# A change to a kernel

A Trainium2 kernel in raw Bass. Each change is traced through the code before it is run; then its result is given, and at the end why.

## The inputs

From the reference program:

~~~python
kernel_name = 'mk_metaformer_d2_conv_nchw96_r2_6967a9'
~~~

The reference program's inputs, by name, type and shape:

~~~text
x: float32 [4, 48, 64, 64]
L0_conv_in_w: float32 [96, 48]
L0_conv_in_b: float32 [96]
L0_conv_dw_w: float32 [96, 1, 3, 3]
L0_conv_dw_b: float32 [96]
L0_conv_x_proj_weight: float32 [4, 5, 96]
L0_conv_dt_projs_weight: float32 [4, 96, 3]
L0_conv_dt_projs_bias: float32 [4, 96]
L0_conv_A_logs: float32 [384, 1]
L0_conv_Ds: float32 [384]
L0_conv_ln_w: float32 [96]
L0_conv_ln_b: float32 [96]
L0_conv_out_w: float32 [48, 96]
L0_conv_out_b: float32 [48]
L0_ffn_W1: float32 [192, 48]
L0_ffn_b1: float32 [192]
L0_ffn_W2: float32 [48, 192]
L0_ffn_b2: float32 [48]
L1_conv_in_proj_w: float32 [192, 48]
L1_conv_conv2d_w: float32 [96, 1, 3, 3]
L1_conv_m_in_proj_w: float32 [192, 96]
L1_conv_m_conv1d_w: float32 [96, 1, 3]
L1_conv_m_conv1d_b: float32 [96]
L1_conv_m_x_proj_w: float32 [38, 96]
L1_conv_m_dt_proj_w: float32 [96, 6]
L1_conv_m_dt_proj_b: float32 [96]
L1_conv_m_A_log: float32 [96, 16]
L1_conv_m_D: float32 [96]
L1_conv_m_out_proj_w: float32 [96, 96]
L1_conv_out_proj_w: float32 [48, 96]
L1_ffn_W1: float32 [192, 48]
L1_ffn_b1: float32 [192]
L1_ffn_W2: float32 [48, 192]
L1_ffn_b2: float32 [48]
~~~

## The kernel

This version passes the check below. Parts that the changes do not touch are left out, as marked.

~~~python
from contextlib import ExitStack
import concourse.bass as bass
from concourse import mybir
F32 = mybir.dt.float32
BF16 = mybir.dt.bfloat16
F16 = mybir.dt.float16
F8 = mybir.dt.float8e5
ALU = mybir.AluOpType
ACT = mybir.ActivationFunctionType
B, C, H, W = 4, 48, 64, 64
T = H * W
DI = 96
K4 = 4
# ... lines 14 to 16 left out
P = 128
J = DI // 32
ROWS = 8
CH = ROWS * W
NCH = T // CH
TC = 1024
NTC = T // TC
EPS5, EPS6 = 0, 1
HID = 4 * C
CIN = 113
# ... lines 27 to 30 left out
LEAD = 4
def done(i):
    return i + 1 + LEAD
def freed(i, slots=2):
    return i + 1 - slots + LEAD
# ... lines 36 to 38 left out
def lead(eng, *sems):
    for sem in sems:
        eng.sem_inc(sem, LEAD)
# ... lines 42 to 50 left out
    def sem(self, name):
        handle = self.nc.alloc_semaphore(name=name)
        self.sems.append(handle)
        return handle
class Weights:
    def __init__(self, nc, m, D, G, ps):
        self.nc, self.D, self.G = nc, D, G
# ... lines 58 to 70 left out
        self.consts, self.loaded, self.filled, self.bias_mm, self.cast, self.made, self.split, self.alog_exp, self.stored = (
            m.sem(f"w_{n}") for n in ("consts", "loaded", "filled", "bias_mm", "cast", "made", "split", "alog_exp", "stored"))
        self.first = [(G[k][:], D[k]) for k in ("cmat", "omat", "eps")]
# ... lines 74 to 82 left out
    def act_load(self, act):
        for dst, src in self.loads:
            act.dma_start(dst, src).then_inc(self.loaded, 16)
    def act_alog(self, act):
        act.wait_ge(self.loaded, 16 * len(self.loads))
        self.nc.scalar.activation(self.G["a1"][:], self.alog1[:], ACT.Exp).then_inc(self.alog_exp, 1)
    def sp_first(self, sp):
        for dst, src in self.first:
            sp.dma_start(dst, src).then_inc(self.consts, 16)
    def sp_store(self, sp):
# ... lines 93 to 99 left out
        for i in range(3):
            sp.dma_start(self.D["dtw0"][i], self.dt_parts[i][:]).then_inc(self.stored, 16)
        sp.wait_ge(self.stored, 16 * 6)
        sp.nop(nofuse=True)
# ... lines 104 to 121 left out
    def dve_make(self, dve):
        nc, G, made, cast = self.nc, self.G, self.made, self.cast
        dve.wait_ge(self.loaded, 16 * len(self.loads))
        for i in range(2):
            nc.vector.tensor_tensor(G[f"conv{i}"][:], bcast(self.in_w[i][:], 3), self.dw[i][:], ALU.mult).then_inc(made, 1)
        for j in range(J):
            nc.vector.tensor_scalar(G["out0"][:, j], self.out0[:, j], self.lnw[:, j:j + 1], None, ALU.mult).then_inc(made, 1)
        dve.wait_ge(self.bias_mm, 1)
        nc.vector.tensor_tensor(G["out0_bias"][:], self.ps, self.outb[:], ALU.add).then_inc(made, 1)
# ... lines 131 to 140 left out
        nc.vector.tensor_scalar(G["a1"][:], G["a1"][:], -1.0, None, ALU.mult).then_inc(made, 1)
class Norm:
# ... lines 143 to 159 left out
    def act_rstd(self, act, i, s):
# ... lines 161 to 164 left out
        self.nc.scalar.activation(self.rs[s][:], self.rs[s][:], ACT.Exp, scale=-0.5).then_inc(self.rstd, 1)
# ... lines 166 to 173 left out
class Ffn:
# ... lines 175 to 182 left out
        self.x_ready, self.biased, self.hid8, self.out_mm, self.out16, self.outb, self.done = (
            m.sem(f"f{layer}_{x}") for x in ("x_ready", "biased", "hid8", "out_mm", "out16", "outb", "done"))
# ... lines 185 to 192 left out
        pe.nop(nofuse=True)
# ... lines 194 to 209 left out
    def dve_hidden(self, dve, i, s):
# ... lines 211 to 213 left out
        for half in range(2):
            self.nc.vector.tensor_scalar(h[:, :, half, :], h[:, :, half, :], b1[:, half:half + 1], 0.0,
                                         ALU.add, ALU.max).then_inc(self.biased, 1)
        dve.wait_ge(self.biased, 2 * i + 2)
        dve.nop(nofuse=True)
        self.nc.vector.tensor_copy(self.h8[s][:], self.h16[s][:], saturate=False).then_inc(self.hid8, 1)
    def pe_out(self, pe, i, s):
        w2 = self.G[f"w2_{self.layer}"]
        pe.wait_ge(self.hid8, i + 1)
        pe.nop(nofuse=True)
# ... lines 224 to 231 left out
    def dve_out(self, dve, i, s, x):
        b2 = self.G[f"b2_{self.layer}"]
        dve.wait_ge(self.out16, i + 1)
        self.nc.vector.tensor_scalar(self.o16[s][:], self.o16[s][:], b2[:, 0:1], None, ALU.add).then_inc(self.outb, 1)
        dve.wait_ge(self.outb, i + 1)
        self.nc.vector.tensor_tensor(x, x, self.o16[s][:], ALU.add).then_inc(self.done, 1)
def tokens(i, size=CH):
    return bass.ds(i * size, size)
def load_x(sp, tile, src, i, sem, size=CH):
    for bl in range(2):
        sp.dma_start(tile[64 * bl:64 * bl + C, :, :], src[bl::2, :, tokens(i, size)].rearrange("p c t -> c p t")).then_inc(sem, 16)
def store_x(sp, dst, tile, i, sem, size=CH):
    for bl in range(2):
        sp.dma_start(dst[bl::2, :, tokens(i, size)].rearrange("p c t -> c p t"), tile[64 * bl:64 * bl + C, :, :]).then_inc(sem, 16)
def store_xn(sp, xpad, tile, i, sem, size=CH):
    rows = size // W
    for bl in range(2):
        sp.dma_start(xpad[bl::2, 0:C, bass.ds(i * rows + 1, rows), :].rearrange("p c r w -> c p (r w)"),
                     tile[64 * bl:64 * bl + C, :, :]).then_inc(sem, 16)
def load_dense(sp, tile, src, i, sem, size=CH):
    sp.dma_start(tile, src[:, :, tokens(i, size)].rearrange("b d t -> d b t")).then_inc(sem, 16)
def store_dense(sp, dst, tile, i, sem, size=CH):
    sp.dma_start(dst[:, :, tokens(i, size)].rearrange("b d t -> d b t"), tile[:]).then_inc(sem, 16)
def load_pack(sp, tile, src, i, sem, size=CH):
    sp.dma_start(tile[:], src[:, :, tokens(i, size)].rearrange("j p t -> p j t")).then_inc(sem, 16)
def store_pack(sp, dst, tile, i, sem, size=CH):
    sp.dma_start(dst[:, :, tokens(i, size)].rearrange("j p t -> p j t"), tile[:]).then_inc(sem, 16)
def load_unpacked(sp, tile, src, i, sem, size=CH):
    for j in range(J):
        sp.dma_start(tile[32 * j:32 * j + 32, :, :],
                     src[j, :, tokens(i, size)].rearrange("(b d) t -> d b t", b=B)).then_inc(sem, 16)
def store_unpacked(sp, dst, tile, i, sem, size=CH):
# ... lines 264 to 266 left out
def in_flight(eng, *stages, slots=SLOTS, chunks=NCS):
    def steps(i0, first, exists):
        for c in first:
# ... lines 270 to 272 left out
    steps(0, range(-slots, 0), lambda i: i >= 0)
    with eng.Fori(0, chunks // slots - 1) as turn:
        steps(slots * turn, range(slots), lambda i: True)
    steps(chunks - slots, range(slots), lambda i: i < slots)
def stages_of(chain, slots=SLOTS, **stages):
    turn = sum(chain.values()) / slots
    start, place = 0, {"load": (slots, 0.5 * turn)}
    for name, length in chain.items():
        place[name] = (slots - 1 - int(start // turn), start % turn)
        start += length
    return [(place[name][0], stage) for name, stage in sorted(stages.items(), key=lambda item: place[item[0]][1])]
def norm_phase(nc, D, G, sems):
    with ExitStack() as scope:
# ... lines 286 to 290 left out
        loaded, stored = ([m.sem(f"n_{n}{s}") for s in range(SLOTS)] for n in ("loaded", "stored"))
# ... lines 292 to 301 left out
        def _(sp):
            weights.sp_first(sp)
            sp.wait_ge(zeroed, SLOTS)
            for s in range(SLOTS):
                sp.sem_inc(stored[s], 32)
            def load(sp, i, s):
                sp.wait_ge(norm.centred, freed(i, SLOTS))
                sp.nop(nofuse=True)
                load_x(sp, x[s], D["x"], i, loaded[s], CS)
            def store(sp, i, s):
                sp.wait_ge(ready, done(i))
                sp.nop(nofuse=True)
                store_xn(sp, D["xpad"], xn[s], i, stored[s], CS)
            in_flight(sp, *stages_of(chain, load=load, store=store))
            weights.sp_store(sp)
            for s in range(SLOTS):
                sp.wait_ge(stored[s], (NCS // SLOTS + 1) * 32)
                sp.nop(nofuse=True)
        @block.tensor
        def _(pe):
            lead(pe, norm.centred)
            pe.wait_ge(weights.consts, 16 * len(weights.first))
            def centre(pe, i, s):
                pe.wait_ge(loaded[s], dma_done(i, s, 32, SLOTS))
                pe.wait_ge(ready, freed(i, SLOTS))
# ... lines 327 to 331 left out
        def _(act):
            act.preload_act_table_set(LOG_EXP_SET)
            weights.act_load(act)
            act.wait_ge(weights.consts, 16 * len(weights.first))
# ... lines 336 to 345 left out
def chunk_pairs(eng, step):
    with eng.Fori(0, NCH // 2 - 1) as pair:
# ... lines 348 to 353 left out
def over_pairs(eng, n, back, step):
    def run(i0, parts, first=False, last=False):
        for mth in parts:
            def at(d):
                c, part = divmod(mth + d, n)
                return None if first and c < 0 or last and c >= 2 else (i0 + c, c % 2, part)
            step(at)
    run(0, range(back), first=True)
    with eng.Fori(0, NCH // 2 - 1) as pair:
        run(2 * pair, range(back, 2 * n + back))
    run(NCH - 2, range(back, 2 * n + back), last=True)
# ... lines 365 to 370 left out
class Conv:
# ... lines 372 to 381 left out
    def products(self, pe, s, b, u):
        r = b % 2
        pe.wait_ge(self.low_out, freed(u))
        self.nc.tensor.matmul(self.q1[r][:], self.inner[:], self.cv[s][0:C + 1, b, 2 * W:2 * W + CH],
                              start=True, stop=True).then_inc(self.inner_mm, 1)
        pe.wait_ge(self.tapped, freed(u))
        out = self.q[r][:].rearrange("d (r w) -> d r w", w=W)
        src = self.cv[s][0:CIN, b, 0:CH].rearrange("c (r w) -> c r w", w=W)
        for tap in (1, 0, 2):
            o, i = COLUMNS[tap]
            last = self.nc.tensor.matmul(out[:, :, o], self.pairs[:, tap, :], src[:, :, i], start=(tap == 1), stop=(tap == 2))
        last.then_inc(self.pair_mm, 1)
    def copy_low(self, act, b, u):
        act.wait_ge(self.inner_mm, done(u))
        act.wait_ge(self.tapped, freed(u))
        self.nc.scalar.activation(self.low[b % 2][:], self.q1[b % 2][:], ACT.Identity).then_inc(self.low_out, 1)
    def add_taps(self, dve, b, u):
# ... lines 399 to 402 left out
        for k, tap in enumerate((1, 0, 2)):
            o, i = COLUMNS[tap]
            if k:
                dve.wait_ge(self.tap, 2 * u + k + LEAD)
            before = acc if k else q
            self.nc.vector.scalar_tensor_tensor(acc[:, :, o], low[:, :, i], self.taps[:, tap:tap + 1], before[:, :, o],
                                                ALU.mult, ALU.add).then_inc(self.tap if k < 2 else self.tapped, 1)
COLUMNS = ((slice(1, W), slice(0, W - 1)), (slice(0, W), slice(0, W)), (slice(0, W - 1), slice(1, W)))
def load_conv(sp, cv, xpad, i, sem):
    sp.dma_start(cv[0:C + 1, :, :],
                 xpad[:, :, bass.ds(i * ROWS, ROWS + 2), :].rearrange("b c r w -> c b (r w)")).then_inc(sem, 16)
    sp.dma_start(cv[64:64 + C + 1, :, 0:CH],
                 xpad[:, :, bass.ds(i * ROWS + 1, ROWS), :].rearrange("b c r w -> c b (r w)")).then_inc(sem, 16)
def conv0_phase(nc, D, G, sems):
    with ExitStack() as scope:
# ... lines 418 to 425 left out
        loaded, stored = ([m.sem(f"a_{n}{s}") for s in range(2)] for n in ("loaded", "stored"))
# ... lines 427 to 434 left out
        def _(sp):
            sp.wait_ge(zeroed, 2)
            for s in range(2):
                sp.sem_inc(stored[s], nst)
                load_conv(sp, cv[s], D["xpad"], s, loaded[s])
            def step(i, s, more):
                if more:
                    sp.wait_ge(conv.pair_mm, done(B * i + B - 1))
                    sp.nop(nofuse=True)
                    load_conv(sp, cv[s], D["xpad"], i + 2, loaded[s])
                sp.wait_ge(act_z, done(B * i + B - 1))
                sp.nop(nofuse=True)
                store_unpacked(sp, D["z0"], z[s], i, stored[s])
                sp.wait_ge(lo, done(i))
                sp.nop(nofuse=True)
                for name, rows in (("dt0", slice(0, B * K4 * R0)), ("bc0", slice(64, DI))):
                    sp.dma_start(D[name][:, :, tokens(i)].rearrange("a r t -> r a t"), bc[s][rows]).then_inc(stored[s], 16)
            chunk_pairs(sp, step)
            for s in range(2):
                sp.wait_ge(stored[s], (NCH // 2 + 1) * nst)
                sp.nop(nofuse=True)
        @block.tensor
        def _(pe):
# ... lines 458 to 463 left out
            def project(i, s, b):
                if b == 0:
                    pe.wait_ge(left, freed(i))
# ... lines 467 to 486 left out
            def split_mid(i, s, b):
                if b == B - 1:
                    act.wait_ge(left, done(i))
                    nc.scalar.activation(bc[s][:, 1, :], rest[s][:], ACT.Identity).then_inc(mid, 1)
            over_pairs(act, B, 4, take((0, low), (1, silu), (3, split_hi), (4, split_mid)))
        @block.vector
        def _(dve):
            conv.lead_dve(dve)
            lead(dve, left, lo)
            def taps(i, s, b):
                dve.wait_ge(act_z, freed(B * i + b))
                conv.add_taps(dve, b, B * i + b)
            def split_left(i, s, b):
                if b == B - 1:
                    dve.wait_ge(hi, done(i))
                    nc.vector.tensor_tensor(rest[s][:], q[s][:], bc[s][:, 0, :], ALU.subtract).then_inc(left, 1)
            def split_lo(i, s, b):
                if b == B - 1:
                    dve.wait_ge(mid, done(i))
                    nc.vector.tensor_tensor(bc[s][:, 2, :], rest[s][:], bc[s][:, 1, :], ALU.subtract).then_inc(lo, 1)
            over_pairs(dve, B, 4, take((0, taps), (3, split_left), (4, split_lo)))
X_PARTS, W_PARTS = (0, 0, 0, 1, 1, 2), (0, 1, 2, 0, 1, 0)
DTR = B * R0
BIAS_ROW = DTR * len(X_PARTS)
def scan0_phase(nc, D, G, sems):
    with ExitStack() as scope:
        m = Mem(nc, scope, sems)
        z, yrow, ycol = (m.sb(f"b_{n}", [P, T]) for n in ("z", "yrow", "ycol"))
        dtx = [m.sb(f"b_dt{k}", [BIAS_ROW + 3, T], BF16) for k in range(K4)]
        bcx = m.sb("b_bc", [DI, T], BF16)
        wdt = m.sb("b_wdt", [BIAS_ROW + 3, K4, P], BF16)
        a0 = m.sb("b_a", [P, K4])
        ds = m.sb("b_ds", [P, K4])
        dsum = m.sb("b_dsum", [P, 1])
        sp_l, dl, da, u, h, g = ([m.sb(f"b_{n}{s}", [P, TC]) for s in range(2)]
# ... lines 522 to 538 stand in the diff
            start = piece * (T // NTC) + part * size
            if not col:
                return tile[:, start:start + size]
            return tile.rearrange("p (h w) -> p w h", h=H)[:, start // H:(start + size) // H, :]
        def by_column(ap, col):
            return ap.rearrange("p (w h) -> p w h", h=H) if col else ap
        def adds_done(j, st):
# ... lines 546 to 581 stand in the diff
            sp.nop(nofuse=True)
# ... lines 583 to 595 stand in the diff
                                                    seen(dtx[k][:], col, piece, TC // CH, v),
                                                    start=True, stop=True)
                        last.then_inc(dt_mm, 1)
                    if st == 0:
# ... lines 600 to 605 stand in the diff
                            last = nc.tensor.matmul(by_column(q[:, v * CH:v * CH + CH], col), G["selbc0"][:, row, :],
                                                    seen(bcx[:], col, piece, TC // CH, v), start=True, stop=True)
                        last.then_inc(ready, 1)
        @block.scalar
        def _(act):
# ... lines 611 to 618 stand in the diff
                        act.wait_ge(dt_mm, done(i))
                        act.wait_ge(delta, freed(i))
                        nc.scalar.activation(sp_l[s][:], q_dt[s][:], ACT.Abs).then_inc(absd, 1)
                        act.wait_ge(absd, done(i))
                        nc.scalar.activation(sp_l[s][:], sp_l[s][:], ACT.Exp, scale=-1.0).then_inc(expd, 1)
                        act.wait_ge(expd, done(i))
# ... lines 625 to 630 stand in the diff
                        act.wait_ge(scanned, freed(i))
                        k = steps[st - 1][0]
                        nc.scalar.activation(da[s][:], dl[s][:], ACT.Exp, scale=a0[:, k:k + 1]).then_inc(da_ready, 1)
# ... lines 634 to 687 stand in the diff
                        k, col, back, piece, first = steps[st]
                        pool.wait_ge(delta, done(i))
                        pool.wait_ge(scanned, freed(i))
                        nc.gpsimd.tensor_tensor(by_column(u[s][:], col), by_column(dl[s][:], col),
                                                seen(z[:], col, piece), ALU.mult).then_inc(u_ready, 1)
                    if st > NTC:
                        i, s = j * n + st - 1, (st - 1) % 2
                        k, col, back, piece, first = steps[st - 1]
                        pool.wait_ge(read, done(i))
                        if st - 1 == 2 * NTC:
                            pool.wait_ge(y_begun, j + 1)
                        y = (yrow, ycol)[col][:, piece * TC:piece * TC + TC]
                        pool.wait_ge(added, adds_done(j, st - 2))
                        nc.gpsimd.tensor_tensor(y, y, g[s][:], ALU.add).then_inc(added, 1)
def back0_phase(nc, D, G, sems):
    with ExitStack() as scope:
        m = Mem(nc, scope, sems)
        xin, x, xn, sq, rs = ([m.sb(f"c_{n}{s}", [P, 2, CS]) for s in range(SLOTS)] for n in ("xin", "x", "xn", "sq", "rs"))
        y, ysq = ([m.sb(f"c_{n}{s}", [P, J, CS]) for s in range(SLOTS)] for n in ("y", "ysq"))
        yrs = [m.sb(f"c_yrs{s}", [P, CS]) for s in range(SLOTS)]
        q = [m.ps(f"c_q{s}", [P, 4, CS]) for s in range(SLOTS)]
        zeroed, mean, centred, squared, var, log, rstd, normed, proj, x1, xn_ready = (
            m.sem(f"c_{n}") for n in ("zeroed", "mean", "centred", "squared", "var", "log", "rstd", "normed", "proj",
                                      "x1", "xn_ready"))
        loaded, stored, stored_n = ([m.sem(f"c_{n}{s}") for s in range(SLOTS)] for n in ("loaded", "stored", "stored_n"))
        ffn = Ffn(nc, m, G, 0, q, sq, rs)
        norm = Norm(nc, m, G, "c1n", EPS6, q, sq, rs)
        chain = {"y_mean": 3.0, "y_centre": 1.0, "y_square": 0.9, "y_var": 3.0, "y_rstd": 0.9, "y_norm": 1.0,
                 "proj": 5.0, "x1": 0.8, **FFN_CHAIN, "store": 0.5,
                 "n_centre": 2.0, "n_square": 0.7, "n_var": 2.0, "n_rstd": 1.5, "n_scale": 0.7, "n_store": 0.5}
        block = scope.enter_context(nc.Block())
        @block.gpsimd
        def _(pool):
            for s in range(SLOTS):
                nc.gpsimd.memset(xin[s][:], 0.0).then_inc(zeroed, 1)
        @block.sync
        def _(sp):
            sp.wait_ge(zeroed, SLOTS)
            for s in range(SLOTS):
                sp.sem_inc(stored[s], 32)
                sp.sem_inc(stored_n[s], 32)
            def load(sp, i, s):
                sp.wait_ge(x1, freed(i, SLOTS))
                sp.nop(nofuse=True)
                load_x(sp, xin[s], D["x"], i, loaded[s], CS)
                load_pack(sp, y[s], D["y0"], i, loaded[s], CS)
            def store(sp, i, s):
                sp.wait_ge(ffn.done, done(i))
                sp.nop(nofuse=True)
                store_x(sp, D["x2"], x[s], i, stored[s], CS)
            def n_store(sp, i, s):
                sp.wait_ge(xn_ready, done(i))
                sp.nop(nofuse=True)
                store_xn(sp, D["xpad"], xn[s], i, stored_n[s], CS)
            in_flight(sp, *stages_of(chain, load=load, store=store, n_store=n_store))
            for s in range(SLOTS):
                sp.wait_ge(stored[s], (NCS // SLOTS + 1) * 32)
                sp.nop(nofuse=True)
                sp.wait_ge(stored_n[s], (NCS // SLOTS + 1) * 32)
                sp.nop(nofuse=True)
        @block.tensor
        def _(pe):
            lead(pe, mean, var, proj, norm.centred, ffn.norm.centred)
            def y_mean(pe, i, s):
                pe.wait_ge(loaded[s], dma_done(i, s, 48, SLOTS))
                pe.wait_ge(xn_ready, freed(i, SLOTS))
# ... lines 754 to 778 left out
        def _(act):
# ... lines 780 to 784 left out
            def y_rstd(act, i, s):
# ... lines 786 to 788 left out
                nc.scalar.activation(yrs[s][:], yrs[s][:], ACT.Exp, scale=-0.5).then_inc(rstd, 1)
# ... lines 790 to 793 left out
        def _(dve):
# ... lines 795 to 798 left out
            def y_norm(dve, i, s):
                dve.wait_ge(rstd, done(i))
                nc.vector.tensor_tensor(y[s][:], y[s][:], bcast(yrs[s][:], J), ALU.mult).then_inc(normed, 1)
            def add_x(dve, i, s):
                dve.wait_ge(proj, done(i))
                dve.wait_ge(stored[s], dma_done(i, s, 32, SLOTS))
                nc.vector.scalar_tensor_tensor(x[s][:], q[s][:, 2:4, :], G["out0_bias"][:, 0:1], xin[s][:], ALU.add,
                                               ALU.add).then_inc(x1, 1)
            def add(dve, i, s):
# ... lines 808 to 811 left out
            in_flight(dve, *stages_of(chain, y_centre=y_centre, y_norm=y_norm, x1=add_x, quantise=ffn.dve_quantise,
                                      hid8=ffn.dve_hidden, add=add, n_scale=n_scale))
def front1_phase(nc, D, G, sems):
    with ExitStack() as scope:
# ... lines 816 to 824 left out
        loaded, stored = ([m.sem(f"d_{n}{s}") for s in range(2)] for n in ("loaded", "stored"))
# ... lines 826 to 834 left out
        def _(sp):
            sp.wait_ge(zeroed, 2)
            for s in range(2):
                sp.sem_inc(stored[s], nst)
                load_conv(sp, cv[s], D["xpad"], s, loaded[s])
            def step(i, s, more):
                last = B * i + B - 1
                if more:
                    sp.wait_ge(gate_mm, done(last))
                    sp.nop(nofuse=True)
                    load_conv(sp, cv[s], D["xpad"], i + 2, loaded[s])
                for ready, name, tile, store in ((gate, "gate1", gt, store_dense), (z_ready, "sz1", sz, store_unpacked),
                                                 (xm_ready, "xm1", xm, store_unpacked)):
                    sp.wait_ge(ready, done(last))
                    sp.nop(nofuse=True)
                    store(sp, D[name], tile[s], i, stored[s])
            chunk_pairs(sp, step)
            for s in range(2):
                sp.wait_ge(stored[s], (NCH // 2 + 1) * nst)
                sp.nop(nofuse=True)
# ... lines 855 to 874 left out
        def _(act):
# ... lines 876 to 887 left out
            def u_of(i, s, b):
                u = B * i + b
                act.wait_ge(u_mm, done(u))
                act.wait_ge(tapped1, freed(u))
                nc.scalar.activation(u1[s][:, b, 2:2 + CH], q_u[:], ACT.Identity).then_inc(u_out, 1)
            def xa_of(i, s, b):
                u = B * i + b
                act.wait_ge(conv.tapped, done(u))
                act.wait_ge(z_mm, freed(u))
# ... lines 897 to 902 left out
        def _(dve):
# ... lines 904 to 906 left out
            def taps(i, s, b):
                dve.wait_ge(xa_ready, freed(B * i + b))
                conv.add_taps(dve, b, B * i + b)
            def taps1(i, s, b):
                u, r = B * i + b, b % 2
                dve.wait_ge(u_out, freed(u, B))
# ... lines 913 to 915 left out
                dve.wait_ge(xm_ready, freed(u))
                nc.vector.tensor_scalar(acc1[r][:], u1[s][:, b, 0:CH], G["l1_c1w"][:, 0:1], None, ALU.mult).then_inc(tap1, 1)
                for tap in (1, 2):
                    dve.wait_ge(tap1, 2 * u + tap + LEAD)
                    nc.vector.scalar_tensor_tensor(acc1[r][:], u1[s][:, b, tap:tap + CH], G["l1_c1w"][:, tap:tap + 1],
                                                   acc1[r][:], ALU.mult, ALU.add).then_inc(tap1 if tap == 1 else tapped1, 1)
            over_pairs(dve, B, 1, take((0, taps), (1, taps1)))
def drive1_phase(nc, D, G, sems):
    with ExitStack() as scope:
        m = Mem(nc, scope, sems)
        xm, ab, e, w, dl, du = ([m.sb(f"e_{n}{s}", [P, J, CH]) for s in range(2)]
                                for n in ("xm", "ab", "e", "w", "dl", "du"))
# ... lines 928 to 931 left out
        (filled, dr_proj, proj, hi, dr_ready, left, mid, lo, dt_mm, absd, expd, one_e, lnd, lost, fixed, delta, driven) = (
            m.sem(f"e_{n}") for n in ("filled", "dr_proj", "proj", "hi", "dr_ready", "left", "mid", "lo", "dt_mm", "absd", "expd",
                                      "one_e", "lnd", "lost", "fixed", "delta", "driven"))
        loaded, stored = ([m.sem(f"e_{n}{s}") for s in range(2)] for n in ("loaded", "stored"))
        nst = 16 * 3
        chain = {"proj": 5.2, "hi": 1.4, "dt_mm": 2.6, "left": 0.1, "mid": 0.1, "lo": 0.1, "bc_store": 0.1, "log": 8.4,
                 "lost": 3.5, "delta": 3.5, "store": 0.1}
        block = scope.enter_context(nc.Block())
        @block.sync
        def _(sp):
            for s in range(2):
                sp.sem_inc(stored[s], nst)
            def load(sp, i, s):
                sp.wait_ge(driven, freed(i))
                sp.nop(nofuse=True)
                load_pack(sp, xm[s], D["xm1"], i, loaded[s], CH)
            def bc_store(sp, i, s):
                sp.wait_ge(lo, done(i))
                sp.nop(nofuse=True)
                sp.dma_start(D["bc1"][:, :, tokens(i, CH)].rearrange("a r t -> r a t"), bc[s][:]).then_inc(stored[s], 16)
            def store(sp, i, s):
                sp.wait_ge(delta, done(i))
                sp.nop(nofuse=True)
                store_pack(sp, D["delta1"], dl[s], i, stored[s], CH)
                sp.wait_ge(driven, done(i))
                sp.nop(nofuse=True)
                store_pack(sp, D["du1"], du[s], i, stored[s], CH)
            in_flight(sp, *stages_of(chain, 2, load=load, bc_store=bc_store, store=store), slots=2, chunks=NCH)
            for s in range(2):
                sp.wait_ge(stored[s], (NCH // 2 + 1) * nst)
                sp.nop(nofuse=True)
        @block.tensor
        def _(pe):
            lead(pe, proj, dr_proj, dt_mm)
            pe.wait_ge(filled, 4)
            def project(pe, i, s):
                pe.wait_ge(loaded[s], dma_done(i, s, 16))
                pe.wait_ge(delta, freed(i))
                pe.wait_ge(left, freed(i))
# ... lines 971 to 978 left out
            def dt_of(pe, i, s):
# ... lines 980 to 982 left out
                last.then_inc(dt_mm, 1)
            in_flight(pe, *stages_of(chain, 2, proj=project, dt_mm=dt_of), slots=2, chunks=NCH)
        @block.scalar
        def _(act):
            lead(act, hi, dr_ready, mid, absd, expd, one_e, lnd)
# ... lines 988 to 996 left out
            def log(act, i, s):
                act.wait_ge(dt_mm, done(i))
                act.wait_ge(delta, freed(i))
                nc.scalar.activation(ab[s][:], q[s][:, 1:4, :], ACT.Abs).then_inc(absd, 1)
                act.wait_ge(absd, done(i))
                nc.scalar.activation(e[s][:], ab[s][:], ACT.Exp, scale=-1.0).then_inc(expd, 1)
                act.wait_ge(expd, done(i))
# ... lines 1004 to 1006 left out
                nc.scalar.activation(ab[s][:], w[s][:], ACT.Ln).then_inc(lnd, 1)
# ... lines 1008 to 1016 left out
        def _(dve):
# ... lines 1018 to 1024 left out
            def rounding(dve, i, s):
                dve.wait_ge(lnd, done(i))
                nc.vector.scalar_tensor_tensor(w[s][:], w[s][:], -1.0, e[s][:], ALU.add, ALU.subtract).then_inc(lost, 1)
                dve.wait_ge(lost, done(i))
                nc.vector.tensor_tensor(ab[s][:], ab[s][:], w[s][:], ALU.subtract).then_inc(fixed, 1)
            def softplus(dve, i, s):
                dve.wait_ge(fixed, done(i))
                dve.wait_ge(stored[s], dma_done(i, s, nst))
                nc.vector.scalar_tensor_tensor(dl[s][:], q[s][:, 1:4, :], 0.0, ab[s][:], ALU.max,
                                               ALU.add).then_inc(delta, 1)
                dve.wait_ge(delta, done(i))
                nc.vector.tensor_tensor(du[s][:], dl[s][:], xm[s][:], ALU.mult).then_inc(driven, 1)
            in_flight(dve, *stages_of(chain, 2, left=split_left, lo=split_lo, lost=rounding, delta=softplus), slots=2, chunks=NCH)
def scan1_phase(nc, D, G, sems):
    with ExitStack() as scope:
        m = Mem(nc, scope, sems)
        dl, du, xm, sz, y = ([m.sb(f"s_{n}{s}", [P, J, CH]) for s in range(2)] for n in ("dl", "du", "xm", "sz", "y"))
# ... lines 1042 to 1046 left out
        q_b, q_c = m.ps("s_qb", [P, CH]), m.ps("s_qc", [P, CH])
        q_y = m.ps("s_qy", [P, J, CH])
        q_a = m.ps("s_qa", [P, J, CH])
        (cleared, d_made, b_mm, b_out, c_mm, da, ub_ready, scanned, kept, read, added, y_ready) = (
            m.sem(f"s_{n}") for n in ("cleared", "d_made", "b_mm", "b_out", "c_mm", "da", "ub_ready", "scanned", "kept",
                                      "read", "added", "y_ready"))
        loaded, stored = ([m.sem(f"s_{n}{s}") for s in range(2)] for n in ("loaded", "stored"))
# ... lines 1054 to 1056 left out
        def _(sp):
            def load(i, s):
                for part in range(3):
                    sp.dma_start(bc[s][32 * part:32 * part + 32, :, :],
                                 D["bc1"][part, :, tokens(i)].rearrange("(g r) t -> r g t", g=4)).then_inc(loaded[s], 16)
                for tile, name in ((dl, "delta1"), (du, "du1"), (xm, "xm1"), (sz, "sz1")):
                    load_pack(sp, tile[s], D[name], i, loaded[s])
            for s in range(2):
                sp.sem_inc(stored[s], 16)
# ... lines 1066 to 1087 left out
        def _(pe):
            lead(pe, b_mm, c_mm, added)
            def b_of(i, s, n):
# ... lines 1091 to 1094 left out
                nc.tensor.matmul(q_b[:], G["seln"][:, n % 8, :], bc[s][:, n // 8, :], start=True, stop=True).then_inc(b_mm, 1)
            def c_of(i, s, n):
                pe.wait_ge(read, done(i * NS + n) - 1)
                nc.tensor.matmul(q_c[:], G["seln"][:, n % 8, :], bc[s][:, 2 + n // 8, :], start=True, stop=True).then_inc(c_mm, 1)
            d_states = [NS // 2 + 2 * j for j in range(J)]
            def add_up(i, s, n):
                if n == 0:
                    pe.wait_ge(y_ready, done(i) - 1)
                pe.wait_ge(read, done(i * NS + n))
# ... lines 1104 to 1109 left out
                last.then_inc(added, 1)
# ... lines 1111 to 1120 left out
        def _(act):
            act.preload_act_table_set(LOG_EXP_SET)
            lead(act, b_out, da, kept)
            def b_out_of(i, s, n):
                k = i * NS + n
                act.wait_ge(b_mm, done(k))
                act.wait_ge(ub_ready, freed(k))
                nc.scalar.activation(bs[n % 2][:], q_b[:], ACT.Identity).then_inc(b_out, 1)
            def decay(i, s, n):
# ... lines 1130 to 1132 left out
                for j in range(J):
                    act.wait_ge(scanned, scans_done(k - 1, j))
                    nc.scalar.activation(q_a[:, j, :], dl[s][:, j, :], ACT.Exp,
                                         scale=G["a1"][:, j, n:n + 1]).then_inc(da, 1)
            def keep(i, s, n):
                act.wait_ge(scanned, scans_done(i * NS + n, J - 1))
# ... lines 1139 to 1149 left out
        def _(pool):
            nc.gpsimd.memset(state[:], 0.0).then_inc(cleared, 1)
            lead(pool, ub_ready)
            with pool.Fori(0, NCH // 2) as pair:
                i0 = 2 * pair
                for s in range(2):
                    i = i0 + s
                    pool.wait_ge(loaded[s], dma_done(i, s, nld))
                    for n in range(NS):
                        k, r = i * NS + n, n % 2
                        pool.wait_ge(b_out, done(k))
                        pool.wait_ge(scanned, scans_done(k - 2, J - 1))
                        nc.gpsimd.tensor_tensor(ub[r][:], du[s][:], bcast(bs[r][:], J), ALU.mult).then_inc(ub_ready, 1)
        @block.vector
        def _(dve):
            lead(dve, read, y_ready)
            dve.sem_inc(scanned, SCAN_LEAD)
            for j in range(J):
                nc.vector.tensor_scalar(dmat[:, j, :], G["ident"][:], G["l1_D"][:, j:j + 1], None, ALU.mult).then_inc(d_made, 1)
            dve.wait_ge(cleared, 1)
            def scans(i, s, n):
                k, r = i * NS + n, n % 2
                dve.wait_ge(ub_ready, done(k))
                dve.wait_ge(read, freed(k))
                dve.wait_ge(kept, freed(k))
                for j in range(J):
                    dve.wait_ge(da, 3 * k + j + 1 + LEAD)
                    nc.vector.tensor_tensor_scan(h[r][:, j, :], q_a[:, j, :], ub[r][:, j, :],
                                                 state[:, n, j:j + 1], ALU.mult, ALU.add).then_inc(scanned, 1)
            def times_c(i, s, n):
                k, r = i * NS + n, n % 2
                dve.wait_ge(scanned, scans_done(k, J - 1))
                dve.wait_ge(c_mm, done(k))
                dve.wait_ge(added, freed(k))
                nc.vector.tensor_tensor(g[r][:], h[r][:], bcast(q_c[:], J), ALU.mult).then_inc(read, 1)
            def outputs(i, s, n):
                dve.wait_ge(added, done(i * NS + NS - 1))
                dve.wait_ge(stored[s], dma_done(i, s, 16))
                nc.vector.tensor_tensor(y[s][:], q_y[:], sz[s][:], ALU.mult).then_inc(y_ready, 1)
# ... lines 1189 to 1200 left out
def back1_phase(nc, D, G, sems):
    with ExitStack() as scope:
# ... lines 1203 to 1207 left out
        loaded, stored = ([m.sem(f"g_{n}{s}") for s in range(SLOTS)] for n in ("loaded", "stored"))
# ... lines 1209 to 1216 left out
        def _(sp):
            sp.wait_ge(zeroed, SLOTS)
            for s in range(SLOTS):
                sp.sem_inc(stored[s], 32)
            def load(sp, i, s):
                sp.wait_ge(x3, freed(i, SLOTS))
                sp.nop(nofuse=True)
                load_x(sp, xin[s], D["x2"], i, loaded[s], CS)
                load_unpacked(sp, y[s], D["ym1"], i, loaded[s], CS)
                load_dense(sp, gt[s][:], D["gate1"], i, loaded[s], CS)
# ... lines 1227 to 1235 left out
        def _(pe):
            lead(pe, inner, proj, ffn.norm.centred)
            def inner_proj(pe, i, s):
                pe.wait_ge(loaded[s], dma_done(i, s, 96, SLOTS))
                pe.wait_ge(ffn.done, freed(i, SLOTS))
# ... lines 1241 to 1261 left out
        def _(dve):
            lead(dve, gated, x3, ffn.done)
            def gate(dve, i, s):
                dve.wait_ge(inner, done(i))
                nc.vector.tensor_tensor(y[s][:], q[s][0:DI, :, :], gt[s][:], ALU.mult).then_inc(gated, 1)
            def add_x(dve, i, s):
                dve.wait_ge(proj, done(i))
                dve.wait_ge(stored[s], dma_done(i, s, 32, SLOTS))
                nc.vector.tensor_tensor(x[s][:], q[s][:, 0:2, :], xin[s][:], ALU.add).then_inc(x3, 1)
            def add(dve, i, s):
# ... lines 1272 to 1290 left out
        D[name] = nc.dram_tensor(f"scratch_{name}", shape, dtype, kind="Internal").ap()
# ... lines 1292 to 1337 left out
        for top, row in ((0, 0), (64, 1)):
# ... lines 1339 to 1423 left out
    D, arrays = {}, {}
# ... lines 1425 to 1427 left out
        D[name] = nc.dram_tensor(f"in_{name}", list(v.shape), mybir.dt.from_np(v.dtype), kind="ExternalInput").ap()
# ... lines 1429 to 1432 left out
~~~

## The check

Each version is built for the chip and then run in the instruction-level simulator with its race detector on. The run must end, and the outputs must be finite and agree with the reference within bounds. A version can fail by a data race, a semaphore race, a deadlock, NaN or inf, wrong values, a read of memory that it has not written, or a refusal by the build. The simulator fills memory that was never written with NaN and refuses most reads of bytes that still belong to an earlier tile. The race detector takes semaphore waits and drains, with what follows from them, as order. Queue order serves between TensorE's matmuls and transposes, except in the row-tile case below; on another engine it does not order a compute instruction's write after an earlier compute instruction's read, whatever the distance. It also counts as data races, when nothing orders them, two engines on one PSUM bank and 32-partition quadrant, reads included; two matmuls from different row tiles of one tiling mode into one bank and quadrant; and two Pool instructions in which different Q7 cores both read or both write the same 16 partitions, the cores being counted from each operand's start partition. A wait on an engine's compute instruction covers its earlier compute instructions. Most reads of SBUF or PSUM bytes last written under another tensor's name are refused, padding included.

## Change 1, to the kernel above

~~~diff
--- before.py
+++ after.py
@@ -522,17 +522,17 @@
                                  for n in ("l", "dl", "da", "u", "h", "g"))
         q_dt = [m.ps(f"b_qdt{s}", [P, TC]) for s in range(2)]
         q_b, q_c = m.ps("b_qb", [P, TC]), m.ps("b_qc", [P, TC])
-        (loaded, j_loaded, y_begun, a_exp, a_ready, d_ready, dt_mm, b_mm, c_mm, absd, expd,
+        (bc_loaded, w_loaded, a_loaded, z_loaded, y_begun, a_exp, a_ready, d_ready, dt_mm, b_mm, c_mm, absd, expd,
          lnd, delta, da_ready, u_ready, driven, scanned, read, added, summed, y_stored) = (
             m.sem(f"b_{n}") for n in (
-                "loaded", "j_loaded", "y_begun", "a_exp", "a_ready", "d_ready",
+                "bc_loaded", "w_loaded", "a_loaded", "z_loaded", "y_begun", "a_exp", "a_ready", "d_ready",
                 "dt_mm", "b_mm", "c_mm", "absd", "expd", "lnd", "delta", "da_ready", "u_ready", "driven", "scanned",
                 "read", "added", "summed", "y_stored"))
         order = [(1, 1, 0), (3, 1, 1), (0, 0, 0), (2, 0, 1)]
         steps = [(k, col, back, NTC - 1 - c if back else c, c == 0) for k, col, back in order for c in range(NTC)]
         n = len(steps)
-        nload = 16 * (4 * K4 + 1)
-        nj = 16 * (1 + len(W_PARTS) + 1 + 2)
+        dt_loaded = [m.sem(f"b_dt_loaded{k}") for k in range(K4)]
+        nw = 16 * (len(W_PARTS) + 1)
         block = scope.enter_context(nc.Block())
         def seen(tile, col, piece, parts=1, part=0):
             size = T // NTC // parts
@@ -546,36 +546,43 @@
             return (n - NTC) * j + max(0, st + 1 - NTC) + LEAD
         @block.sync
         def _(sp):
-            for k, _, _ in order:
+            def load_dt(k):
                 row = 0
                 for part in range(3):
                     count = X_PARTS.count(part)
                     src = D["dt0"][part, DTR * k:DTR * k + DTR, :].unsqueeze(0).broadcast_to([count, DTR, T])
-                    sp.dma_start(dtx[k][row:row + count * DTR, :], src).then_inc(loaded, 16)
+                    sp.dma_start(dtx[k][row:row + count * DTR, :], src).then_inc(dt_loaded[k], 16)
                     row += count * DTR
-                sp.dma_start(dtx[k][row:row + 3, :], D["ones"].broadcast_to([3, T])).then_inc(loaded, 16)
-            sp.dma_start(bcx[:], D["bc0"].rearrange("a r t -> (a r) t")).then_inc(loaded, 16)
-            sp.sem_inc(y_stored, 16)
-            def load(j):
-                sp.wait_ge(u_ready, j * n + LEAD)
-                sp.nop(nofuse=True)
-                sp.dma_start(z[:], D["z0"][bass.ds(j, 1)].rearrange("o p t -> (o p) t")).then_inc(j_loaded, 16)
-                sp.wait_ge(da_ready, j * n + LEAD)
-                sp.nop(nofuse=True)
+                sp.dma_start(dtx[k][row:row + 3, :], D["ones"].broadcast_to([3, T])).then_inc(dt_loaded[k], 16)
+            def load_w(j):
                 for g, part in enumerate(W_PARTS):
                     sp.dma_start(wdt[DTR * g:DTR * g + DTR].rearrange("r k p -> r (k p)"),
-                                 D["dtw0"][part, 0:DTR, bass.ds(j * (K4 * P), K4 * P)]).then_inc(j_loaded, 16)
+                                 D["dtw0"][part, 0:DTR, bass.ds(j * (K4 * P), K4 * P)]).then_inc(w_loaded, 16)
                 sp.dma_start(wdt[BIAS_ROW:BIAS_ROW + 3].rearrange("r k p -> r (k p)"),
-                             D["dtw0"][:, DTR, bass.ds(j * (K4 * P), K4 * P)]).then_inc(j_loaded, 16)
-                sp.dma_start(a0[:], D["l0_alog"][bass.ds(j, 1)].rearrange("o p k -> (o p) k")).then_inc(j_loaded, 16)
-                sp.dma_start(ds[:], D["l0_Ds"][bass.ds(j, 1)].rearrange("o p k -> (o p) k")).then_inc(j_loaded, 16)
+                             D["dtw0"][:, DTR, bass.ds(j * (K4 * P), K4 * P)]).then_inc(w_loaded, 16)
+            def load_a(j):
+                sp.dma_start(a0[:], D["l0_alog"][bass.ds(j, 1)].rearrange("o p k -> (o p) k")).then_inc(a_loaded, 16)
+                sp.dma_start(ds[:], D["l0_Ds"][bass.ds(j, 1)].rearrange("o p k -> (o p) k")).then_inc(a_loaded, 16)
+            def load_z(j):
+                sp.dma_start(z[:], D["z0"][bass.ds(j, 1)].rearrange("o p t -> (o p) t")).then_inc(z_loaded, 16)
+            def reload(j):
+                for used, load in ((dt_mm, load_w), (da_ready, load_a), (u_ready, load_z)):
+                    sp.wait_ge(used, j * n + LEAD)
+                    sp.nop(nofuse=True)
+                    load(j)
             def store(j):
                 sp.wait_ge(summed, done(j))
                 sp.nop(nofuse=True)
                 sp.dma_start(D["y0"][bass.ds(j, 1)].rearrange("o p t -> (o p) t"), yrow[:]).then_inc(y_stored, 16)
-            load(0)
+            load_w(0)
+            load_dt(order[0][0])
+            load_a(0)
+            load_z(0)
+            sp.dma_start(bcx[:], D["bc0"].rearrange("a r t -> (a r) t")).then_inc(bc_loaded, 16)
+            for k, _, _ in order[1:]:
+                load_dt(k)
             with sp.Fori(0, J - 1) as j:
-                load(j + 1)
+                reload(j + 1)
                 store(j)
             store(J - 1)
             sp.wait_ge(y_stored, 16 * (J + 1))
@@ -583,13 +590,14 @@
         @block.tensor
         def _(pe):
             lead(pe, dt_mm, b_mm, c_mm)
-            pe.wait_ge(loaded, nload)
             with pe.Fori(0, J) as j:
-                pe.wait_ge(j_loaded, nj * j + nj)
+                pe.wait_ge(w_loaded, nw * j + nw)
                 for st in range(n + 1):
                     if st < n:
                         i, s = j * n + st, st % 2
                         k, col, back, piece, first = steps[st]
+                        if first:
+                            pe.wait_ge(dt_loaded[k], 64)
                         pe.wait_ge(delta, freed(i))
                         for v in range(TC // CH):
                             last = nc.tensor.matmul(by_column(q_dt[s][:, v * CH:v * CH + CH], col), wdt[:, k, :],
@@ -600,6 +608,8 @@
                         continue
                     i = j * n + st - 1
                     k, col, back, piece, first = steps[st - 1]
+                    if st == 1:
+                        pe.wait_ge(bc_loaded, 16)
                     for q, row, used, ready in ((q_b, k, driven, b_mm), (q_c, K4 + k, read, c_mm)):
                         pe.wait_ge(used, freed(i + 1))
                         for v in range(TC // CH):
@@ -611,8 +621,6 @@
             act.preload_act_table_set(LOG_EXP_SET)
             lead(act, absd, expd, lnd, da_ready)
             with act.Fori(0, J) as j:
-                act.wait_ge(j_loaded, nj * j + nj)
-                nc.scalar.activation(a0[:], a0[:], ACT.Exp).then_inc(a_exp, 1)
                 for st in range(n + 1):
                     if st < n:
                         i, s = j * n + st, st % 2
@@ -625,6 +633,8 @@
                         nc.scalar.activation(sp_l[s][:], sp_l[s][:], ACT.Ln, bias=G["eps"][:, 2:3]).then_inc(lnd, 1)
                     if st > 0:
                         if st == 1:
+                            act.wait_ge(a_loaded, 32 * j + 32)
+                            nc.scalar.activation(a0[:], a0[:], ACT.Exp).then_inc(a_exp, 1)
                             act.wait_ge(a_ready, j + 1)
                         i, s = j * n + st - 1, (st - 1) % 2
                         act.wait_ge(delta, done(i))
@@ -634,54 +644,59 @@
                     if st == NTC:
                         act.wait_ge(d_ready, j + 1)
                         act.wait_ge(y_stored, 16 * j + 16)
+                        act.wait_ge(z_loaded, 16 * j + 16)
                         nc.scalar.activation(yrow[:], z[:], ACT.Identity, scale=dsum[:, 0:1]).then_inc(y_begun, 1)
         @block.vector
         def _(dve):
             lead(dve, delta, driven, scanned, read, summed)
-            with dve.Fori(0, J) as j:
-                dve.wait_ge(j_loaded, nj * j + nj)
+            def delta_of(i, s):
+                dve.wait_ge(lnd, done(i))
+                dve.wait_ge(da_ready, freed(i))
+                dve.wait_ge(u_ready, freed(i))
+                nc.vector.scalar_tensor_tensor(dl[s][:], q_dt[s][:], 0.0, sp_l[s][:], ALU.max, ALU.add).then_inc(delta, 1)
+            def scan(j, st):
+                i, s = j * n + st, st % 2
+                k, col, back, piece, first = steps[st]
+                way = slice(None, None, -1) if back else slice(None)
+                dve.wait_ge(u_ready, done(i))
+                dve.wait_ge(b_mm, done(i))
+                nc.vector.tensor_tensor(u[s][:], u[s][:], q_b[:], ALU.mult).then_inc(driven, 1)
+                dve.wait_ge(driven, done(i))
+                dve.wait_ge(da_ready, done(i))
+                dve.wait_ge(scanned, done(i) - 1)
+                carried = 0.0 if first else h[1 - s][:, 0:1] if back else h[1 - s][:, TC - 1:TC]
+                nc.vector.tensor_tensor_scan(h[s][:, way], da[s][:, way], u[s][:, way], carried, ALU.mult,
+                                             ALU.add).then_inc(scanned, 1)
+                dve.wait_ge(scanned, done(i))
+                dve.wait_ge(c_mm, done(i))
+                if st < NTC:
+                    dve.wait_ge(summed, j + LEAD)
+                    nc.vector.tensor_tensor(ycol[:, piece * TC:piece * TC + TC], h[s][:], q_c[:], ALU.mult).then_inc(read, 1)
+                else:
+                    dve.wait_ge(added, adds_done(j, st - 2))
+                    nc.vector.tensor_tensor(g[s][:], h[s][:], q_c[:], ALU.mult).then_inc(read, 1)
+            def turn(j, more):
+                dve.wait_ge(a_loaded, 32 * j + 32)
                 nc.vector.reduce_sum(dsum[:], ds[:], mybir.AxisListType.X).then_inc(d_ready, 1)
                 dve.wait_ge(a_exp, j + 1)
                 nc.vector.tensor_scalar(a0[:], a0[:], -1.0, None, ALU.mult).then_inc(a_ready, 1)
-                for st in range(n + 1):
-                    if st < n:
-                        i, s = j * n + st, st % 2
-                        dve.wait_ge(lnd, done(i))
-                        dve.wait_ge(da_ready, freed(i))
-                        dve.wait_ge(u_ready, freed(i))
-                        nc.vector.scalar_tensor_tensor(dl[s][:], q_dt[s][:], 0.0, sp_l[s][:], ALU.max,
-                                                       ALU.add).then_inc(delta, 1)
-                    if st > 0:
-                        i, s = j * n + st - 1, (st - 1) % 2
-                        k, col, back, piece, first = steps[st - 1]
-                        way = slice(None, None, -1) if back else slice(None)
-                        dve.wait_ge(u_ready, done(i))
-                        dve.wait_ge(b_mm, done(i))
-                        nc.vector.tensor_tensor(u[s][:], u[s][:], q_b[:], ALU.mult).then_inc(driven, 1)
-                        dve.wait_ge(driven, done(i))
-                        dve.wait_ge(da_ready, done(i))
-                        dve.wait_ge(scanned, done(i) - 1)
-                        carried = 0.0 if first else h[1 - s][:, 0:1] if back else h[1 - s][:, TC - 1:TC]
-                        nc.vector.tensor_tensor_scan(h[s][:, way], da[s][:, way], u[s][:, way], carried, ALU.mult,
-                                                     ALU.add).then_inc(scanned, 1)
-                        dve.wait_ge(scanned, done(i))
-                        dve.wait_ge(c_mm, done(i))
-                        if st - 1 < NTC:
-                            dve.wait_ge(summed, j + LEAD)
-                            nc.vector.tensor_tensor(ycol[:, piece * TC:piece * TC + TC], h[s][:], q_c[:],
-                                                    ALU.mult).then_inc(read, 1)
-                        else:
-                            dve.wait_ge(added, adds_done(j, st - 3))
-                            nc.vector.tensor_tensor(g[s][:], h[s][:], q_c[:], ALU.mult).then_inc(read, 1)
+                for st in range(n):
+                    if st + 1 < n or more:
+                        delta_of(j * n + st + 1, (st + 1) % 2)
+                    scan(j, st)
                 dve.wait_ge(added, adds_done(j, n - 1))
                 nc.vector.tensor_tensor(yrow[:].rearrange("p (h w) -> p h w", h=H),
                                         yrow[:].rearrange("p (h w) -> p h w", h=H),
                                         ycol[:].rearrange("p (w h) -> p h w", w=W), ALU.add).then_inc(summed, 1)
+            delta_of(0, 0)
+            with dve.Fori(0, J - 1) as j:
+                turn(j, True)
+            turn(J - 1, False)
         @block.gpsimd
         def _(pool):
             lead(pool, u_ready, added)
             with pool.Fori(0, J) as j:
-                pool.wait_ge(j_loaded, nj * j + nj)
+                pool.wait_ge(z_loaded, 16 * j + 16)
                 for st in range(n + 1):
                     if st < n:
                         i, s = j * n + st, st % 2
~~~

### Trace

1. Hunks in order, all in `scan0_phase`.
 - Semaphores: `loaded` and `j_loaded` become `bc_loaded`, `w_loaded`, `a_loaded`, `z_loaded` and four `dt_loaded[k]`. `nload` and `nj` go, and `nw = 16 * (len(W_PARTS) + 1)` comes.
 - SP: the loads split into `load_dt`, `load_w`, `load_a`, `load_z` and `reload`. The first-load order changes. The removed block also holds `sp.sem_inc(y_stored, 16)`.
 - PE: waits on `w_loaded` per turn, `dt_loaded[k]` when `first`, and `bc_loaded` at `st == 1`.
 - ACT: the Exp of `a0` moves to `st == 1`, and a `z_loaded` wait is added before the `yrow` write.
 - DVE: `delta_of` runs one step ahead and crosses turns. `scan` and `turn` are new, and the last turn is peeled.
 - Pool: the per-turn wait becomes `z_loaded`.

2. Load counts. `W_PARTS` has 6 entries, so `load_w` issues 7 DMAs, 112 = `nw`. `load_dt` issues 3 + 1 DMAs, 64, matching `pe.wait_ge(dt_loaded[k], 64)`. `load_a` issues 2, matching `32 * j + 32`. `load_z` issues 1, matching `16 * j + 16`. The Trainium skill's DMA page warns that two DMAs in flight on one semaphore can fill each other's partial counts. Here each wait asks for the total of everything issued so far, and the next batch is issued only after its users ran, so the partial-count case does not arise.

3. Who writes each tile before its first read? PE in turn 0 reads `wdt` (waited) and `dtx[k]` for k = 1 at st 0, 3 at st 4, 0 at st 8, 2 at st 12 (`first` is `c == 0`; NTC = 4, n = 16). Each has its wait. `bcx` is first read at st 1, after `bc_loaded`. ACT and DVE touch `a0` and `ds` after `a_loaded`. Pool reads `z` after `z_loaded`. All are covered.

4. Reload hazards. Can `load_w(1)` overwrite weights in use? It waits `dt_mm >= 16 + 4`, all 16 products of turn 0. `load_a(1)` waits `da_ready >= 20`, the last decay. That decay also follows `a_ready`, which follows the `reduce_sum` of `ds` on DVE. `load_z(1)` is issued after the same `da_ready` wait, which on ACT comes after the `yrow` activation reading `z`, and after `u_ready >= 20` for Pool. `dsum` is rewritten only after `a_loaded` 64, which follows that same decay. These close.

5. DVE run-ahead: does `delta_of(i+1)` before `scan(i)` make a cycle? With turn 0, st = 2: DVE has finished scan 1 and delta 2, and waits `lnd` for 3. ACT iteration 3 needs `dt_mm` 3 and delta 1. Before it, ACT iteration 2 needs delta 1 and `scanned, freed(1)` = 4, which is the lead alone. PE iteration 3 needs delta 1 and, before it, iteration 2's b/c of step 1 needs `driven` and `read` of step 0. All exist. Then `scan(2)` needs `b_mm` 2, from PE iteration 3 with driven 1, present; `da` 2, from ACT iteration 3 with delta 2 and scan 0, present; and `u` 2, with delta 2 and scan 0, present. No cycle.

6. The `a0` hand-over at the start of turn 0: DVE issues `delta_of(0, 0)`, then waits `a_exp >= 1`. ACT does log 0, log 1 (`delta, freed(1)` = 4, the lead alone), then Exp of `a0`. Log 1 needs PE's `dt_mm` for 1, whose delta wait is also 4. So `a_exp` arrives, DVE negates, and ACT passes `a_ready`. Closed.

7. Overwrites of `dl[s]`: `delta_of(i)` waits `da_ready` and `u_ready` at `freed(i)`, i.e. both readers of step i − 2. `q_dt[s]` and `sp_l[s]` are rewritten only after `delta, freed(i)`. For `g[s]`, the old `adds_done(j, st - 3)` with st one higher equals the new `adds_done(j, st - 2)`. The wait is unchanged.

8. Turn boundary: DVE at st = 15 waits `lnd` of 16 before `scan(0, 15)`. PE needs `w_loaded` 224, which needs `dt_mm` 20, given by PE iteration 15. ACT first does da 15, needing delta 15 and scan 13, both earlier on DVE. SP is then at `reload(1)`, not blocked behind `store(0)`, because `reload(j + 1)` comes first. By itself this boundary has no cycle.

9. `y_stored`. ACT at `st == NTC` in turn 0 executes `act.wait_ge(y_stored, 16 * j + 16)`, i.e. `>= 16`. Who increments it? In the former version `sp.sem_inc(y_stored, 16)` stood after the `bcx` DMA and supplied this first 16. Does any new line replace it? The new sync block runs `load_w(0)`, `load_dt(order[0][0])`, `load_a(0)`, `load_z(0)`, the `bcx` DMA, `load_dt` for three more k, and the `Fori`; none of these names `y_stored`. The hunk's printed after-lines number 43, as its header states, so nothing is cut from it. The `lead` calls of PE, ACT, DVE and Pool do not list `y_stored`, and `Mem.sem` as printed only allocates the handle. The only increment left is the DMA in `store(j)`.

10. Following that. `store(0)` waits `summed, done(0)` = 5, of which 4 are the lead; the fifth comes from DVE's end-of-turn add in turn 0. That add waits `added, adds_done(0, 15)` = 12 + 4. Pool's add of step 8 waits `y_begun, j + 1`, which is the very ACT instruction held behind `y_stored >= 16`. SP itself never reaches `store(0)`: `reload(1)` wants `dt_mm >= 20`, and PE stalls too.

11. Where each engine stops. ACT finishes log 4 and da 3, then stops at `y_stored`, value 0. DVE does delta 4 and scan 3, then waits in `delta_of(5)` for `lnd` 5, which ACT never gives. PE issues dt 5 and the step-4 b/c products, then dt 6 waits for delta 4, present, and its step-5 b product waits for `driven` 4, absent. Pool waits for delta 5 after its u of step 4. SP waits for `dt_mm` 20. No engine can move.

12. Cross-check with the final count: `sp.wait_ge(y_stored, 16 * (J + 1))` asks for 64, while three stores give 48. The unchanged constants still include the removed 16, so even the tail wait could never be met.

13. Does anything fail earlier? Up to step 4 of turn 0, the accesses in steps 2 to 7 are ordered and all operand tiles are written. The new instructions keep their previous operands and engines, so no new build rule applies. Six more semaphores are allocated net (two gone, eight added); the total cannot be counted from the printed lines, but the growth is small.

14. Weighing: the lost pre-increment of `y_stored` stops ACT on every schedule in the first turn, and the others stall behind it. No race or bad value is met before it. The forecast is a hang in the scan phase.

Verdict before the run: it deadlocks (chance of passing: 2 in 100).

### Result

The version deadlocked.

~~~text
DeadlockException: Deadlock detected!
simulate(): machine quiescent with 13 timeline(s) still parked — deadlock:
  Core 0: SP waits for PE, PE waits for DVE, DVE waits for ACT, ACT waits for SP.
  The program has branches, so an instruction said to be still to come may never run.
  Core 0: SP is stuck at I-1442 (EventSemaphore, just before kernel.py:559): b_dt_mm (Sem148) is 11 and must be >= 20. PE I-1517 (Matmult, kernel.py:603) adds 1 on each pass of its loop, and PE is stuck in that loop at I-1581; 15 more instructions would add to it.
  Core 0: PE is stuck at I-1581 (Matmult, kernel.py:616): b_driven (Sem157) is 8 and must be >= 9. DVE I-1962 (TensorTensor, kernel.py:663) adds 1 on each pass of its loop, and DVE is stuck in that loop at I-2028; 31 more instructions would add to it.
  Core 0: DVE is stuck at I-2028 (EventSemaphore, just before kernel.py:656): b_lnd (Sem153) is 9 and must be >= 10. ACT I-1721 (Activation, kernel.py:633) adds 1 on each pass of its loop, and ACT is stuck in that loop at I-1785; 15 more instructions would add to it.
  Core 0: ACT is stuck at I-1785 (EventSemaphore, just before kernel.py:648): b_y_st
~~~

## Trying a fix

Step 9 found the fault. The message's ACT, stuck at kernel.py:648, is its `y_stored` wait; that line is cut at `b_y_st`. `b_lnd` 9 of 10, `b_driven` 8 of 9 and `b_dt_mm` 11 of 20 follow. The repair restores `sp.sem_inc(y_stored, 16)` before the loop.

~~~diff
--- before.py
+++ after.py
@@ -580,4 +580,5 @@
             load_z(0)
             sp.dma_start(bcx[:], D["bc0"].rearrange("a r t -> (a r) t")).then_inc(bc_loaded, 16)
+            sp.sem_inc(y_stored, 16)
             for k, _, _ in order[1:]:
                 load_dt(k)
~~~

ACT then finds 16 in turn 0, and 32 and 48 once `store(0)` and `store(1)` land; the tail gets its 64. `reload(j + 1)` needs nothing from `store(j)`, so SP reaches each store. The increment precedes every store on SP, which leaves the counts ordered. The remaining risk is a fault past step 4 that the hang hid, mainly in the run-ahead of `delta_of` over turns; its waits recount as closed. Chance of passing: 93 in 100.

The patched version passed the check.

The run confirms the patch: with the increment back, all three turns finish and the checked orders and values hold, though the patched version was not run on a chip. It cures the fault and gives up nothing of the change; the split load semaphores and the run-ahead of `delta_of` stay. The run tested the hunks together, so none is proven alone.

## Why change 1 failed

A wait whose only remaining increment lies behind it cannot be met; the rule follows from the code. Before the change, `sp.sem_inc(y_stored, 16)` after the `bcx` load stood in for the store of an earlier turn, which turn 0 does not have. A chip would hang as well: the Trainium skill's page on debugging hangs lists unsatisfiable semaphore waits as a cause. Not run on a chip.

The trace in hindsight. The forecast was right. Step 9 decided it by searching the new SP block for any increment of `y_stored`, and step 10 closed the cycle. Step 11's stopping points of ACT, DVE, PE and SP match the message; the printed part does not name Pool. Step 12's 48 against 64 is right by the code, though the failing run never reached that wait. The pass of the patched version, which differs only by the restored increment, agrees with steps 2 to 8 on the new load waits, the reloads and the DVE run-ahead. Step 9 also relied on `Mem.sem` as printed and on the printed `lead` calls.

To carry over. When a rewrite of a load prologue splits its semaphores, check that every pre-increment in the removed lines survives, or that the waits that counted it are lowered to match. For each first-turn wait such as `16 * j + 16`, name the increment that meets it without depending on that wait.
